# A change to a kernel

A Trainium2 kernel in raw Bass. Each change is traced through the code before it is run; then its result is given, and at the end why.

## The inputs

From the reference program:

~~~python
kernel_name = 'mk_audio_tower_d1_tok_audfeat256_r4_b17c08'
~~~

The reference program's inputs, by name, type and shape:

~~~text
x: float32 [32, 750, 64]
L0_tok_A_log: float32 [3, 64, 64]
L0_tok_D: float32 [3, 64]
L0_tok_W_dbc: float32 [3, 129, 64]
L0_tok_W_dt: float32 [3, 64, 1]
L0_tok_b_dt: float32 [3, 64]
L0_attn_Wqkv: float32 [192, 64]
L0_attn_bqkv: float32 [192]
L0_attn_Wproj: float32 [64, 64]
L0_attn_bproj: float32 [64]
L0_attn_temperature: float32 [1, 8, 1, 1]
L0_ffn_gate_w: float32 [64, 16]
L0_ffn_gate_b: float32 [16]
L0_ffn_w1: float32 [16, 64, 128]
L0_ffn_w2: float32 [16, 64, 128]
L0_ffn_w3: float32 [16, 128, 64]
~~~

## The kernel

This version passes the check below. Parts that the changes do not touch are left out, as marked.

~~~python
from contextlib import ExitStack
import concourse.bass as bass
from concourse import mybir
ALU = mybir.AluOpType
ACT = mybir.ActivationFunctionType
AXX = mybir.AxisListType.X
F32 = mybir.dt.float32
F32R = mybir.dt.float32r
BF16 = mybir.dt.bfloat16
I32 = mybir.dt.int32
BATCH, SEQ, C = 32, 750, 64
GROUPS, NB = 2, 8
NS = 64
LAYERS = 3
LEN = [750, 375, 187]
CW = [375, 375, 374]
NC = [16, 8, 4]
PEEL = 4
EXP_ZERO = -104.0
LN_EPS = 1e-5
H, D = 8, 8
NT = 187
TP = 94
TOK = 2 * TP
TILES = 2 * NB
QUARTERS = NB // 2
QC = 2 * TOK
QU = 8
QKVW = 216
SETUP_V = 2
NE, TOPK, HID = 16, 2, 128
QUAD = 288
FEATS = QUAD + 72
FT, FTN = 120, 3
NORM_EPS = 1e-12
BIG_NEG = -3.0e38
def program(nc, a, out):
    SCALE = float(D) ** 0.25
    with ExitStack() as ctx:
        def sb(name, shape, dt=F32):
            return ctx.enter_context(nc.sbuf_tensor(name, shape, dt))
        def sem(name):
            return ctx.enter_context(nc.semaphore(name))
        pairs = [ctx.enter_context(nc.psum_tensor(f"pair{i}", [128, 2, 512], F32)) for i in range(4)]
        bank = [pairs[i // 2][:, i % 2, :] for i in range(8)]
        x0 = sb("x0", [128, NB * 750])
        big = sb("big", [128, 24000])
        Bn, Cn = big[:, 0:6000], big[:, 6000:12000]
        delta, u = big[:, 12000:18000], big[:, 18000:24000]
        xl = [x0[:, :], big[:, 3000:6000], big[:, 9000:9000 + NB * 187]]
        tmp = sb("tmp", [128, 3256])
# ... lines 52 to 54 left out
        blocks = sb("blocks", [128, 128])
# ... lines 56 to 67 left out
        A = sb("A", [128, LAYERS, NS])
        AT = sb("AT", [64, LAYERS, 128])
# ... lines 70 to 95 left out
        fastblk = sb("fastblk", [128, 128])
        onehot = sb("onehot", [128, NS])
        count = sb("count", [1, 1], I32)
        Aslot = sb("Aslot", [128, NS])
        def two(at, n):
            return [tmp[:, at + n * j:at + n * j + n] for j in range(2)]
        eT, rT, uT, lT = (two(750 * k, 375) for k in range(4))
        bcT, gT = two(0, 750), two(1500, 750)
        dA, hT = two(0, 750), two(1500, 750)
        sel = tmp[:, 3000:3128]
        def pick(at, rows, n, count=2):
            return [big[0:rows, at + n * j:at + n * j + n] for j in range(count)]
        qF, kF = (([t.rearrange("p (u f) -> p u f", f=FEATS) for t in pick(at, TP, QU * FEATS)])
# ... lines 109 to 125 left out
        S = LAYERS
# ... lines 127 to 131 left out
        zeroed = sem("zeroed")
        setup_v = sem("setup_v")
        setup_a = sem("setup_a")
        x_in = sem("x_in")
        projz = [sem(f"projz{i}") for i in range(S)]
        proj = [sem(f"proj{i}") for i in range(S)]
        evac = [sem(f"evac{i}") for i in range(S)]
# ... lines 139 to 147 left out
        dec_v = [sem(f"dec_v{i}") for i in range(S)]
        dec_p = [sem(f"dec_p{i}") for i in range(S)]
        bcd = [sem(f"bcd{i}") for i in range(S)]
        gsum = [sem(f"gsum{i}") for i in range(S)]
        ug = [sem(f"ug{i}") for i in range(S)]
        y0 = [sem(f"y0{i}") for i in range(S)]
        seld = [sem(f"seld{i}") for i in range(S)]
        bcast = [sem(f"bcast{i}") for i in range(S)]
        decay = [sem(f"decay{i}") for i in range(S)]
        scan = [sem(f"scan{i}") for i in range(S)]
        hc = [sem(f"hc{i}") for i in range(S)]
        ysum = [sem(f"ysum{i}") for i in range(S)]
        pooled = sem("pooled")
# ... lines 161 to 184 left out
        out_v = sem("out_v")
# ... lines 186 to 204 left out
        PARAMS, LATER = 16 * len(first), 16 * len(later)
        KU = [n // 2 for n in NC]
        STEP = [3, 3, 5]
        DECV, DECP = 10, 3
        Q, LN = QUARTERS, 2 * QUARTERS
        NRV, NRA, GTN = 5, 3, 23
        FF = NE * 2
        FCH = QUARTERS
        def col(t, c, w):
            return t[:, bass.ds(c * w, w)]
        def wait_alone(eng, sem, value):
            eng.wait_ge(sem, value)
            eng.sem_inc(waited, 1)
        def over_slots(eng, skip, work):
            n = eng.value_load(count[0:1, 0:1], min_val=0, max_val=NS)
            with eng.Fori(0, PEEL) as s:
                with eng.If(n > s):
                    work(s)
                with eng.Else():
                    skip(s, 1)
            with eng.If(n > PEEL):
                with eng.Fori(PEEL, NS) as s:
                    work(s)
            with eng.Else():
                skip(PEEL, NS - PEEL)
            eng.nop()
        block = ctx.enter_context(nc.Block())
        @block.sync
        def _(sp):
            sp.sem_inc(out_d, 16)
            sp.dma_start(x0[:, :], a["x"][:, 0, :]).then_inc(x_in, 16)
            sp.wait_ge(zeroed, 2)
            for dst, src in later:
                sp.dma_start(dst, src).then_inc(later_in, 16)
            with sp.Fori(0, GROUPS) as g:
                with sp.If(g < 1):
                    sp.wait_ge(pooled, g * 3 + 1)
                    for i, name in enumerate(("w1", "w2")):
                        for k in range(2):
                            sp.dma_start(x0[64 * k:64 * k + 64, 2048 * i:2048 * i + 2048], a[name]).then_inc(staged, 16)
                    sp.wait_ge(split_v, 2)
                with sp.Else():
                    sp.nop()
                with sp.If(g < GROUPS - 1):
                    sp.wait_ge(pooled, g * 3 + 1)
                    sp.dma_start(x0[:, :], a["x"][:, 1, :]).then_inc(x_in, 16)
                with sp.Else():
                    sp.nop()
                with sp.Fori(0, FCH) as j:
                    sp.wait_ge(out_v, g * FCH + j + 2)
                    sp.dma_start(out[:, bass.ds((g * FCH + j) * 2, 2), :],
                                 resid[:, bass.ds(j * 2 * TOK, 2 * TOK)].rearrange("p (b t) -> p b t", b=2)[:, :, 0:NT]
                                 ).then_inc(out_d, 16)
            sp.wait_ge(out_d, 16 * (FCH * GROUPS + 1))
        @block.tensor
        def _(pe):
            for i in range(S):
                pe.sem_inc(gsum[i], 2)
                pe.sem_inc(bcast[i], KU[i])
            pe.sem_inc(at_p, 2)
            pe.sem_inc(down_p, 4)
            def scan_layer(g, l):
                n, w, U, x = NC[l], CW[l], KU[l], xl[l]
                if l:
                    wait_alone(pe, pooled, g * 3 + l)
                else:
                    wait_alone(pe, x_in, g * 16 + 16)
                with pe.Fori(0, n // 2) as i:
                    for k in range(2):
                        c = i * 2 + k
                        pe.wait_ge(relud[l], g * n + c + 1)
                        pe.matmul(bank[4 + k][:, 0:w], wZ[:, l, :], col(x, c, w), start=True, stop=True)\
                            .then_inc(projz[l], 1)
                        pe.wait_ge(evac[l], g * n + c + 1)
                        pe.matmul(bank[k][:, 0:w], wB[:, l, :], col(x, c, w), start=True, stop=True)
                        pe.matmul(bank[2 + k][:, 0:w], wC[:, l, :], col(x, c, w), start=True, stop=True)\
                            .then_inc(proj[l], 1)
                pe.wait_ge(dec_v[l], g * DECV + 2)
                pe.transpose(bank[6][:, 0:128], amax2[:, :, :].rearrange("p a n -> p (a n)"), ident[:, :])\
                    .then_inc(dec_p[l], 1)
                pe.wait_ge(dec_v[l], g * DECV + 5)
                pe.matmul(bank[6][:, 128:129], tri[:, :], slow[:, :], start=True, stop=True)
                pe.matmul(bank[6][0:1, 130:131], slow[0:64, :], ones64[:, :], start=True, stop=True)\
                    .then_inc(dec_p[l], 1)
                pe.wait_ge(dec_v[l], g * DECV + 9)
                pe.matmul(bank[6][:, 256:256 + NS], AT[:, l, :], onehot[0:64, :], start=True, stop=True)\
                    .then_inc(dec_p[l], 1)
                wait_alone(pe, dec_v[l], g * DECV + 10)
                with pe.Fori(0, U // 2) as i:
                    for k in range(2):
                        q = i * 2 + k
                        pe.wait_ge(bcd[l], g * U + q + 1)
                        pe.wait_ge(ug[l], g * U + q + 1)
                        for b in range(2):
                            mm = pe.matmul(pairs[2 + k][:, b, 0:w], fastblk[:, :], bcT[k][:, w * b:w * b + w],
                                           start=True, stop=True)
                        mm.then_inc(gsum[l], 1)
                wait_alone(pe, ug[l], g * U + U + 2)
                def work(s):
                    wait_alone(pe, seld[l], (g * NS + s) + 2)
                    with pe.Fori(0, U // 2) as i:
                        for k in range(2):
                            q = i * 2 + k
                            pe.wait_ge(hc[l], (g * NS + s) * U + q + 1)
                            for b in range(2):
                                pe.matmul(pairs[k][:, b, 0:w], sel, col(Bn, q * 2 + b, w), start=True, stop=True)
                            for b in range(2):
                                mm = pe.matmul(pairs[2 + k][:, b, 0:w], sel, col(Cn, q * 2 + b, w), start=True, stop=True)
                            mm.then_inc(bcast[l], 1)
                def skip(s, m):
                    pe.wait_ge(bcast[l], (g * NS + s) * U + U)
                    pe.sem_inc(bcast[l], m * U)
                over_slots(pe, skip, work)
            def attention(g):
                def center(r, m, dst):
                    pe.matmul(dst[:, 0:QC], centering[:, :], resid[:, QC * r:QC * r + QC], start=True, stop=True)\
                        .then_inc(cen_p, 1)
                def variance(r, m, dst):
                    pe.wait_ge(csq_a, g * LN + m + 1)
                    pe.matmul(dst[:, 0:QC], averaging[:, :], sqT[r % 2], start=True, stop=True).then_inc(var_p, 1)
                def project_qkv(r):
                    for i in range(4 * r, 4 * r + 4):
                        pe.wait_ge(qkv_v, g * TILES + i + 1)
                        pe.matmul(bank[i % 4][0:TP, 0:384], xn[r][:, TP * (i % 4):TP * (i % 4) + TP], wqkv[:, :],
                                  start=True, stop=True).then_inc(qkv_p, 1)
                def moments(n):
                    r = n // 2
# ... lines 332 to 359 left out
                def attend(n):
                    pe.wait_ge(kv_v, g * NB + n + 3)
                    pe.wait_ge(qt_a, g * FTN * NB + FTN * n + FTN + 2)
                    pe.wait_ge(att_v, g * NB + n + 1)
                    for k in range(2):
                        for f in range(FTN):
                            for b in range(2):
                                mm = pe.matmul(bank[4 + n % 2][64 * b:64 * b + 64, TOK * k:TOK * k + TOK],
                                               kvm[n % 2][:, k, FTN * b + f, :], qT[n % 2][:, f, TOK * b:TOK * b + TOK],
                                               start=(f == 0), stop=(f == FTN - 1))
                    mm.then_inc(at_p, 1)
                def project(r):
                    pe.wait_ge(att_v, g * NB + 2 * r + 4)
                    pe.wait_ge(lo_v, (g * Q + r) * 2) if r else None
                    pe.matmul(bank[6][:, 0:QC], wproj[:, :], attT[r % 2], start=True, stop=True).then_inc(pr_p, 1)
                def gates(r):
                    for t in range(4):
                        mm = pe.matmul(bank[6][0:TP, 2 * NE * t:2 * NE * t + 2 * NE], xn[Q + r][:, TP * t:TP * t + TP],
                                       gatew[:, :], start=True, stop=True)
                    mm.then_inc(gt_p, 1)
                def duplicate(r, b, dst):
                    for k in range(2):
                        mm = pe.matmul(dst[64 * k:64 * k + 64, 0:QC], ident[:, 64 * b:64 * b + 64], xn[Q + r],
                                       start=True, stop=True)
                    mm.then_inc(dup_p, 1)
                def dispatch_transposed(r):
                    pe.wait_ge(gt_v, (g * Q + r) * GTN + GTN)
                    for t in range(4):
                        mm = pe.transpose(dispatchT[:, TP * t:TP * t + TP],
                                          d3[:, r % 2, 2 * t:2 * t + 2, :].rearrange("p b e -> p (b e)"),
                                          identb[0:TP, 0:TP])
                    mm.then_inc(dt_p, 1)
                pe.wait_ge(later_in, LATER)
                pe.wait_ge(pooled, g * 3 + 3)
                for r in range(0, Q, 2):
                    for i in (r, r + 1):
                        pe.wait_ge(xn_v, g * LN + i - 1) if r else None
                        center(i, i, bank[4 + i % 2])
                    if r:
# ... lines 399 to 435 left out
            def experts(g):
                pe.wait_ge(split_v, 2)
                wait_alone(pe, dt_a, g * Q + Q)
                with pe.Fori(0, FCH) as j:
# ... lines 440 to 442 left out
                    def up(e, b, hi, lo, dst, signal):
                        cols = slice(HID * e, HID * e + HID)
                        pe.matmul(dst, hi[:, cols], xj[b], start=True, stop=False)
                        pe.matmul(dst, lo[:, cols], xj[b], start=False, stop=True).then_inc(signal, 1)
                    def down(e):
                        for b in range(2):
                            i = 2 * e + b
                            pe.wait_ge(hid_v, step0 + i + 3)
                            pe.matmul(bank[6][64 * b:64 * b + 64, 0:2 * TOK], w3[:, e, :], hidT[i % 4],
                                      start=(e == 0), stop=(e == NE - 1)).then_inc(down_p, 1)
                    for e in range(NE):
# ... lines 454 to 456 left out
                        for b in range(2):
                            pe.wait_ge(sd_v, step0 + 2 * e + b + 1)
                            c = NE * b + e
                            pe.matmul(bank[4 + b][:, 0:2 * TOK], dsel[:, c:c + 1].to_broadcast([96, 128]), dj,
                                      start=True, stop=True).then_inc(dw_p, 1)
                        for b in range(2):
                            pe.wait_ge(hid_v, step0 + 2 * e + b + 1)
                            up(e, b, w2h, w2l, bank[2 + b][:, 0:2 * TOK], h2_p)
                        if e == 1:
                            pe.wait_ge(out_v, g * FCH + j + 1)
                        if e:
                            down(e - 1)
                    down(NE - 1)
            pe.wait_ge(params_in, PARAMS)
            pe.wait_ge(setup_v, SETUP_V)
            with pe.Fori(0, GROUPS) as g:
                pe.wait_ge(out_v, g * FCH + 1)
                for l in range(S):
                    scan_layer(g, l)
                attention(g)
                experts(g)
        @block.scalar
        def _(act):
# ... lines 480 to 485 left out
            def scan_layer(g, l):
                n, w, U = NC[l], CW[l], KU[l]
                act.preload_act_table_set("natural_log_exp_and_others")
                with act.Fori(0, n // 2) as i:
                    for k in range(2):
                        c = i * 2 + k
                        act.wait_ge(projz[l], g * n + c + 1)
                        act.wait_ge(corr[l], g * n + c + 1)
                        act.activation(eT[k][:, 0:w], bank[4 + k][:, 0:w], ACT.Abs, bias=bdt[:, l:l + 1])\
                            .then_inc(absd[l], 1)
                        wait_alone(act, proj[l], g * n + c + 1)
                        act.activation(col(Bn, c, w), bank[k][:, 0:w], ACT.Copy)
                        act.activation(col(Cn, c, w), bank[2 + k][:, 0:w], ACT.Copy).then_inc(evac[l], 1)
                        act.wait_ge(absd[l], g * n + c + 1)
                        act.wait_ge(dlt[l], g * n + c + 1)
                        act.activation(eT[k][:, 0:w], eT[k][:, 0:w], ACT.Exp, scale=-1.0).then_inc(expd[l], 1)
                        act.wait_ge(expd[l], g * n + c + 1)
                        act.activation(lT[k][:, 0:w], eT[k][:, 0:w], ACT.Ln, bias=1.0).then_inc(lnd[l], 1)
                act.wait_ge(dec_v[l], g * DECV + 10)
                wait_alone(act, y0[l], g * U + U)
                def work(s):
                    wait_alone(act, bcast[l], (g * NS + s) * U + U)
                    act.activation(sel, blocks[:, :], ACT.Copy, scale=onehot[:, bass.ds(s, 1)]).then_inc(seld[l], 1)
                    with act.Fori(0, U // 2) as i:
                        for k in range(2):
                            q = i * 2 + k
                            wait_alone(act, scan[l], ((g * NS + s) * U + q + 1) * STEP[l])
                            act.activation(dA[k][:, 0:2 * w], col(delta, q, 2 * w), ACT.Exp,
                                           scale=Aslot[:, bass.ds(s, 1)]).then_inc(decay[l], 1)
                def skip(s, m):
                    act.wait_ge(decay[l], (g * NS + s) * U + 2)
                    act.sem_inc(seld[l], m)
                    act.sem_inc(decay[l], m * U)
                over_slots(act, skip, work)
            def attention(g):
                def squares(r, m, src):
                    act.wait_ge(cen_p, g * LN + m + 1)
                    act.activation(sqT[r % 2], src[:, 0:QC], ACT.Square).then_inc(csq_a, 1)
                def deviation(r, m, src):
                    act.wait_ge(var_p, g * LN + m + 1)
                    act.activation(xn[m], src[:, 0:QC], ACT.Ln, bias=eps[:, :]).then_inc(dev_a, 1)
                    act.wait_ge(dev_a, (g * LN + m) * 2 + 1)
                    act.activation(xn[m], xn[m], ACT.Exp, scale=-0.5).then_inc(dev_a, 1)
                def qk_squares(r):
                    act.wait_ge(qkv_v, g * TILES + 4 * r + 8)
                    act.wait_ge(nrm_v, (g * Q + r - 1) * NRV + 1) if r else None
                    act.activation(sq.rearrange("p (u k c) -> p u k c", k=2, c=64),
                                   qkv[:, QU * r:QU * r + QU, 0:144].rearrange("p u (k c) -> p u k c", k=2)[:, :, :, 0:64],
                                   ACT.Square).then_inc(nrm_a, 1)
                def qk_norms(r):
                    act.wait_ge(nrm_v, (g * Q + r) * NRV + 2)
                    act.activation(norm[r], norm[r], ACT.Ln).then_inc(nrm_a, 1)
                    act.wait_ge(nrm_a, (g * Q + r) * NRA + 2)
                    act.activation(norm[r], norm[r], ACT.Exp, scale=-0.5).then_inc(nrm_a, 1)
                def linear(r):
                    act.wait_ge(nrm_v, (g * Q + r) * NRV + NRV)
                    act.wait_ge(ones_g, g + 1)
                    units = slice(QU * r, QU * r + QU)
                    act.wait_ge(qt_p, (g * NB + 2 * r - 2) * FTN) if r > 1 else None
                    act.activation(qF[r % 2][:, :, QUAD:FEATS], qkv[:, units, 0:72], ACT.Copy).then_inc(lin_a, 1)
                    act.wait_ge(kv_p, g * NB + 2 * r - 2) if r > 1 else None
                    act.activation(kF[r % 2][:, :, QUAD:FEATS], qkv[:, units, 72:144], ACT.Copy).then_inc(lin_a, 1)
                def q_features(n):
                    act.wait_ge(at_p, g * NB + n + 1)
                    for f in range(FTN):
                        t = FTN * n + f
                        act.wait_ge(qt_p, g * FTN * NB + t + 1)
                        act.activation(qT[n % 2][:, f, :], bank[2 + t % 2][0:FT, 0:QC], ACT.Copy).then_inc(qt_a, 1)
                def reciprocal(n):
                    r = n // 2
                    act.wait_ge(pr_p, g * Q + r - 1) if r > 1 else None
                    act.wait_ge(at_p, g * NB + n + 3)
                    dst = attT[r % 2][:, TOK * (n % 2):TOK * (n % 2) + TOK]
                    act.activation(dst, bank[4 + n % 2][:, TOK:2 * TOK], ACT.Ln).then_inc(rec_a, 1)
                    act.wait_ge(rec_a, (g * NB + n) * 2 + 1)
                    act.activation(dst, dst, ACT.Exp, scale=-1.0).then_inc(rec_a, 1)
                def high(r, b, src):
                    act.wait_ge(dup_p, (g * Q + r) * 2 + b + 1)
                    act.activation(xs[:, b, QC * r:QC * r + QC], src[:, 0:QC], ACT.Copy).then_inc(hi_a, 1)
                def dispatch_transposed(r):
                    act.wait_ge(dt_p, g * Q + r + 1)
                    act.activation(d3T[:, QC * r:QC * r + QC], dispatchT, ACT.Copy)\
                        .then_inc(dt_a, 1)
# ... lines 569 to 611 left out
            def experts(g):
                act.preload_act_table(ACT.Silu)
                with act.Fori(0, FCH) as j:
                    step0 = (g * FCH + j) * FF
                    for i in range(FF):
                        act.wait_ge(h1_p, step0 + i + 1)
                        act.wait_ge(sd_v, step0 + i + 1)
                        act.activation(sT[i % 2], bank[i % 2][:, 0:2 * TOK], ACT.Silu).then_inc(silu_a, 1)
# ... lines 620 to 632 left out
        def _(v):
# ... lines 634 to 673 left out
            def split_experts():
                v.wait_ge(staged, 64)
                v.tensor_copy(w1h[:, :], x0[:, 0:2048])
                v.tensor_copy(w2h[:, :], x0[:, 2048:4096]).then_inc(split_v, 1)
                v.wait_ge(split_v, 1)
                v.tensor_tensor(w1l[:, :], x0[:, 0:2048], w1h[:, :].bitcast(F32), ALU.subtract)
                v.tensor_tensor(w2l[:, :], x0[:, 2048:4096], w2h[:, :].bitcast(F32), ALU.subtract).then_inc(split_v, 1)
            def scan_layer(g, l):
                n, w, U, x = NC[l], CW[l], KU[l], xl[l]
                def relu(c, k):
                    v.wait_ge(absd[l], g * n + c + 1)
                    v.tensor_scalar(rT[k][:, 0:w], bank[4 + k][:, 0:w], bdt[:, l:l + 1], 0.0, ALU.add, ALU.max)\
                        .then_inc(relud[l], 1)
# ... lines 687 to 706 left out
                def then(ins, last=True):
                    if last:
                        step[0] += 1
                        ins.then_inc(dec_v[l], 1)
                        v.wait_ge(dec_v[l], g * DECV + step[0])
# ... lines 712 to 724 left out
                v.wait_ge(dec_p[l], g * DECP + 3)
                v.tensor_copy(Aslot[:, :], bank[6][:, 256:256 + NS]).then_inc(dec_v[l], 1)
                assert step[0] == DECV - 1
                with v.Fori(0, U // 2) as i:
                    for k in range(2):
                        q = i * 2 + k
                        v.wait_ge(gsum[l], g * U + q + 3)
                        v.tensor_tensor(gT[k][:, 0:2 * w].rearrange("p (b t) -> p b t", b=2), pairs[2 + k][:, :, 0:w],
                                        col(u, q, 2 * w).rearrange("p (b t) -> p b t", b=2), ALU.mult).then_inc(ug[l], 1)
                        v.wait_ge(ug[l], g * U + q + 3)
                        y = col(x, q, 2 * w)
                        v.scalar_tensor_tensor(y, y, dskip[:, l:l + 1], gT[k][:, 0:2 * w], ALU.mult, ALU.add)\
                            .then_inc(y0[l], 1)
                def work(s):
                    with v.Fori(0, U // 2) as i:
                        for k in range(2):
                            q = i * 2 + k
                            unit = (g * NS + s) * U + q
                            h = hT[k]
                            v.wait_ge(bcast[l], unit + 1 + U)
                            bu = pairs[k][:, :, 0:w]
                            v.tensor_tensor(bu, bu, col(u, q, 2 * w).rearrange("p (b t) -> p b t", b=2), ALU.mult)\
                                .then_inc(scan[l], 1)
                            v.wait_ge(decay[l], unit + 3)
                            v.wait_ge(ysum[l], unit + 1)
                            parts = STEP[l] - 1
                            m = 2 * w // parts
                            for p in range(parts):
                                v.wait_ge(scan[l], (unit + 2) * STEP[l] + (1 + p if l == 0 else 1))
                                b, off = divmod(p * m, w)
                                first = h[:, p * m - 1:p * m] if l == 0 and p else 0.0
                                v.tensor_tensor_scan(h[:, p * m:p * m + m], dA[k][:, p * m:p * m + m],
                                                     pairs[k][:, b, off:off + m], first, ALU.mult, ALU.add)\
                                    .then_inc(scan[l], 1)
                            v.wait_ge(scan[l], (unit + 3) * STEP[l])
                            h2 = h[:, 0:2 * w].rearrange("p (b t) -> p b t", b=2)
                            v.tensor_tensor(h2, h2, pairs[2 + k][:, :, 0:w], ALU.mult).then_inc(hc[l], 1)
                def skip(s, m):
                    v.wait_ge(hc[l], (g * NS + s) * U + 2)
                    v.sem_inc(scan[l], m * U * STEP[l])
                    v.sem_inc(hc[l], m * U)
                over_slots(v, skip, work)
                v.wait_ge(ysum[l], (g + 1) * NS * U + 2)
                v.wait_ge(y0[l], g * U + U)
                if l < S - 1:
                    L2 = LEN[l + 1]
                    y = x.rearrange("p (b t) -> p b t", b=NB)[:, :, 0:2 * L2].rearrange("p b (t k) -> p b t k", k=2)
                    v.tensor_tensor(xl[l + 1].rearrange("p (b t) -> p b t", b=NB), y[:, :, :, 0], y[:, :, :, 1], ALU.add)\
                        .then_inc(pooled, 1)
                else:
                    v.wait_ge(out_d, g * FCH * 16 + 16)
                    v.tensor_copy(resid[:, :].rearrange("p (b t) -> p b t", b=NB)[:, :, 0:NT],
                                  x.rearrange("p (b t) -> p b t", b=NB)).then_inc(pooled, 1)
            def bc(t, m):
                return t.unsqueeze(len(t.shape)).to_broadcast(list(t.shape) + [m])
            def over(t, m, at):
                shape = list(t.shape)
                shape.insert(at, m)
                return t.unsqueeze(at).to_broadcast(shape)
            def attention(g):
                def normalize(r, m, src):
                    v.wait_ge(dev_a, (g * LN + m) * 2 + 2)
                    v.tensor_tensor(xn[m], src[:, 0:QC], xn[m], ALU.mult).then_inc(xn_v, 1)
                def qkv_bias(r):
                    for i in range(4 * r, 4 * r + 4):
                        v.wait_ge(qkv_p, g * TILES + i + 1)
                        dst = qkv[:, 2 * i:2 * i + 2, :].rearrange("p b (k c) -> p b k c", c=72)[:, :, :, 0:64]
                        v.tensor_tensor(dst, bank[i % 4][0:TP, 0:384].rearrange("p (b k c) -> p b k c", b=2, k=3),
                                        bqkv[0:TP, :].rearrange("p (b k c) -> p b k c", b=2, k=3), ALU.add)\
                            .then_inc(qkv_v, 1)
                def norm_step(r, i, ins):
                    ins.then_inc(nrm_v, 1)
                    v.wait_ge(nrm_v, (g * Q + r) * NRV + i)
                def qk_sums(r):
                    v.wait_ge(nrm_a, (g * Q + r) * NRA + 1)
                    norm_step(r, 1, v.tensor_reduce(norm[r].rearrange("p u h -> p (u h)"),
                                                    sq.rearrange("p (n d) -> p n d", d=D), AXX, ALU.add))
                    norm_step(r, 2, v.tensor_tensor(norm[r], norm[r], over(floor[0:TP, :], QU, 1), ALU.max))
                def heads(r, at):
                    return qkv[:, QU * r:QU * r + QU, at:at + 64].rearrange("p u (h d) -> p u h d", d=D)
                def qk_scale(r):
                    v.wait_ge(nrm_a, (g * Q + r) * NRA + 3)
                    norm_step(r, 3, v.tensor_tensor(norm[r], norm[r], over(fscale[0:TP, :], QU, 1), ALU.mult))
                    norm_step(r, 4, v.tensor_tensor(heads(r, 72), heads(r, 72), bc(norm[r][:, :, 8:16], D), ALU.mult))
                    norm_step(r, 5, v.tensor_tensor(heads(r, 0), heads(r, 0), bc(norm[r][:, :, 0:8], D), ALU.mult))
                def q_products(r):
                    v.wait_ge(qt_p, (g * NB + 2 * r - 2) * FTN) if r > 1 else None
                    products(v, qF[r % 2], heads(r, 0)).then_inc(qf_v, 1)
                def moments(n):
                    v.wait_ge(kv_p, g * NB + n + 1)
                    v.wait_ge(at_p, g * NB + n + 1)
                    src = bank[n % 2][0:FT, 0:2 * FTN * 65].rearrange("p (f c) -> p f c", c=65)
                    v.tensor_tensor(kvm[n % 2][:, 0], src[:, :, 1:65], featw[:, :, :], ALU.mult)
                    v.tensor_tensor(kvm[n % 2][:, 1], src[:, :, 0:1].to_broadcast([FT, 2 * FTN, 64]), featw[:, :, :],
                                    ALU.mult).then_inc(kv_v, 1)
                def attend(n):
                    v.wait_ge(rec_a, (g * NB + n) * 2 + 2)
                    dst = attT[n // 2 % 2][:, TOK * (n % 2):TOK * (n % 2) + TOK]
                    v.tensor_tensor(dst, bank[4 + n % 2][:, 0:TOK], dst, ALU.mult).then_inc(att_v, 1)
                def low(r, b, src):
                    v.wait_ge(hi_a, (g * Q + r) * 2 + b + 1)
                    dst = xs[64:128, b, QC * r:QC * r + QC]
                    v.tensor_tensor(dst, src[64:128, 0:QC], dst.bitcast(F32), ALU.subtract).then_inc(lo_v, 1)
# ... lines 828 to 872 left out
                def then(ins):
                    step[0] += 1
                    ins.then_inc(gt_v, 1)
                    v.wait_ge(gt_v, (g * Q + r) * GTN + step[0])
# ... lines 877 to 882 left out
                def first_of(src, top, dst):
                    then(v.tensor_tensor(eq, src, bc(top, NE), ALU.is_equal))
                    then(v.tensor_tensor(eq, eq, over(ridx[0:TP, :], QU, 1), ALU.mult))
                    then(v.tensor_reduce(first, eq, AXX, ALU.max))
                    then(v.tensor_tensor(dst, eq, bc(first, NE), ALU.is_equal))
# ... lines 888 to 893 left out
                def finish():
                    v.wait_ge(gt_a, g * Q + r + 1)
                    then(v.tensor_tensor(lg, lg, mask, ALU.mult))
                    then(v.tensor_reduce(den, lg, AXX, ALU.add))
                    then(v.reciprocal(den, den))
                    then(v.tensor_tensor(lg, lg, bc(den, NE), ALU.mult))
                    then(v.tensor_copy(d[:, :, 0:16], lg))
                    then(v.tensor_tensor(lg, lg, d[:, :, 0:16], ALU.subtract))
                    then(v.tensor_copy(d[:, :, 16:32], lg))
                    then(v.tensor_tensor(lg, lg, d[:, :, 16:32], ALU.subtract))
                    v.tensor_copy(d[:, :, 32:48], lg).then_inc(gt_v, 1)
                    assert step[0] == GTN - 1
# ... lines 906 to 933 left out
        def _(pool):
            for i in range(S):
                pool.sem_inc(ysum[i], 2)
            def scan_layer(g, l):
                n, w, U, x = NC[l], CW[l], KU[l], xl[l]
                with pool.Fori(0, n // 2) as i:
                    for k in range(2):
                        c = i * 2 + k
                        wait_alone(pool, expd[l], g * n + c + 1)
                        pool.tensor_scalar(uT[k][:, 0:w], eT[k][:, 0:w], 1.0, 1.0, ALU.mult, ALU.add).then_inc(onep[l], 1)
                        pool.wait_ge(relud[l], g * n + c + 3)
                        pool.wait_ge(lnd[l], g * n + c + 1)
                        pool.tensor_tensor(lT[k][:, 0:w], lT[k][:, 0:w], rT[k][:, 0:w], ALU.add).then_inc(wsum[l], 1)
                wait_alone(pool, dlt[l], g * n + n + 2)
                with pool.Fori(0, U // 2) as i:
                    for k in range(2):
                        q = i * 2 + k
                        pool.wait_ge(gsum[l], g * U + q + 1)
                        pool.tensor_tensor(bcT[k][:, 0:2 * w], col(Bn, q, 2 * w), col(Cn, q, 2 * w), ALU.mult)\
                            .then_inc(bcd[l], 1)
                wait_alone(pool, dec_v[l], g * DECV + 10)
                def work(s):
                    with pool.Fori(0, U // 2) as i:
                        for k in range(2):
                            q = i * 2 + k
                            unit = (g * NS + s) * U + q
                            pool.wait_ge(hc[l], unit + 3)
                            pool.wait_ge(ysum[l], unit + 2)
                            y = col(x, q, 2 * w)
                            pool.tensor_tensor(y, y, hT[k][:, 0:2 * w], ALU.add).then_inc(ysum[l], 1)
                def skip(s, m):
                    pool.wait_ge(ysum[l], (g * NS + s) * U + 2)
                    pool.sem_inc(ysum[l], m * U)
                over_slots(pool, skip, work)
            def attention(g):
                wait_alone(pool, pooled, g * 3 + 3)
                pool.memset(qkv[:, :, 64:72], 1.0)
                pool.memset(qkv[:, :, 136:144], 1.0).then_inc(ones_g, 1)
                for r in range(Q):
                    k4 = qkv[:, QU * r:QU * r + QU, 72:136].rearrange("p u (h d) -> p u h d", d=D)
                    pool.wait_ge(nrm_v, (g * Q + r) * NRV + 4)
                    if r > 1:
                        pool.wait_ge(kv_p, g * NB + 2 * r - 2)
                    products(pool, kF[r % 2], k4).then_inc(kf_g, 1)
            with pool.Fori(0, GROUPS) as g:
                for l in range(S):
                    scan_layer(g, l)
                attention(g)
def products(eng, dst, t):
    at = 0
    for k in range(D):
        m = D - k
        ins = eng.tensor_tensor(dst[:, :, at:at + H * m].rearrange("p u (h d) -> p u h d", d=m),
                                t[:, :, :, 0:m], t[:, :, :, k:D], ALU.mult)
        at += H * m
    return ins
def shape_constants():
# ... lines 991 to 995 left out
    def put(row, head, weight):
        featw[row, 8 * head:8 * head + 8] = weight
# ... lines 998 to 1013 left out
    tri[:64] = np.tile((n[:, None] < n[None, :]).astype(f), (1, 2))
    return {
        "ident": np.eye(128, dtype=f), "blocks": (half[:, None] == half[None, :]).astype(f), "tri": tri,
        "slotno": np.tile(np.arange(NS, dtype=f), (128, 1)), "ridx": np.tile(np.arange(NE, 0, -1, dtype=f), (128, 1)),
        "featw": np.tile(featw.reshape(FTN, FT, 64).transpose(1, 0, 2), (1, 2, 1)),
        "dsel": dsel.reshape(6 * NE, 2 * NE),
        "floor": np.tile(np.array([NORM_EPS ** 2 / D ** 0.5] * 8 + [NORM_EPS ** 2] * 8, f), (128, 1)),
# ... lines 1021 to 1023 left out
def laid_out(i):
    import numpy as np
    i = {k: np.asarray(x) for k, x in i.items()}
    def rows(x, n=128):
        return np.tile(x.reshape(1, -1), (n, 1))
# ... lines 1029 to 1031 left out
    a = {
# ... lines 1033 to 1035 left out
        "alog": np.tile(alog.transpose(1, 0, 2), (2, 1, 1)),
        "alogT": np.tile(alog.transpose(2, 0, 1), (1, 1, 2)),
        "dskip": np.tile(i["L0_tok_D"].T, (2, 1)), "bdt": np.tile(i["L0_tok_b_dt"].T, (2, 1)),
        "wqkv": i["L0_attn_Wqkv"].T, "bqkv": rows(np.tile(i["L0_attn_bqkv"], 2)),
        "wproj": i["L0_attn_Wproj"].T, "bproj": np.tile(i["L0_attn_bproj"][:, None], (2, 1)),
# ... lines 1041 to 1046 left out
def kernel(**inputs):
# ... lines 1048 to 1052 left out
    a = {k[3:]: nc.dram_tensor(k, x.shape, mybir.dt.from_np(x.dtype), kind="ExternalInput").ap()
         for k, x in arrays.items()}
    out = nc.dram_tensor("out", (128, 16, NT), F32, kind="ExternalOutput").ap()
# ... lines 1056 to 1060 left out
~~~

## The check

Each version is built for the chip and then run in the instruction-level simulator with its race detector on. The run must end, and the outputs must be finite and agree with the reference within bounds. A version can fail by a data race, a semaphore race, a deadlock, NaN or inf, wrong values, a read of memory that it has not written, or a refusal by the build. The simulator fills memory that was never written with NaN and refuses most reads of bytes that still belong to an earlier tile.

## Change 1, to the kernel above

~~~diff
--- before.py
+++ after.py
@@ -102,7 +102,7 @@
         eT, rT, uT, lT = (two(750 * k, 375) for k in range(4))
         bcT, gT = two(0, 750), two(1500, 750)
         dA, hT = two(0, 750), two(1500, 750)
-        sel = tmp[:, 3000:3128]
+        sel = two(3000, 128)
         def pick(at, rows, n, count=2):
             return [big[0:rows, at + n * j:at + n * j + n] for j in range(count)]
         qF, kF = (([t.rearrange("p (u f) -> p u f", f=FEATS) for t in pick(at, TP, QU * FEATS)])
@@ -205,6 +205,8 @@
         PARAMS, LATER = 16 * len(first), 16 * len(later)
         KU = [n // 2 for n in NC]
         STEP = [3, 3, 5]
+        PARTS = 4
+        POOLED = 2 * PARTS + 1
         DECV, DECP = 10, 3
         Q, LN = QUARTERS, 2 * QUARTERS
         NRV, NRA, GTN = 5, 3, 23
@@ -217,14 +219,17 @@
             eng.sem_inc(waited, 1)
         def over_slots(eng, skip, work):
             n = eng.value_load(count[0:1, 0:1], min_val=0, max_val=NS)
-            with eng.Fori(0, PEEL) as s:
-                with eng.If(n > s):
-                    work(s)
-                with eng.Else():
-                    skip(s, 1)
+            with eng.Fori(0, PEEL // 2) as i:
+                for k in range(2):
+                    s = i * 2 + k
+                    with eng.If(n > s):
+                        work(s, k)
+                    with eng.Else():
+                        skip(s, 1)
             with eng.If(n > PEEL):
-                with eng.Fori(PEEL, NS) as s:
-                    work(s)
+                with eng.Fori(PEEL // 2, NS // 2) as i:
+                    for k in range(2):
+                        work(i * 2 + k, k)
             with eng.Else():
                 skip(PEEL, NS - PEEL)
             eng.nop()
@@ -232,13 +237,17 @@
         @block.sync
         def _(sp):
             sp.sem_inc(out_d, 16)
-            sp.dma_start(x0[:, :], a["x"][:, 0, :]).then_inc(x_in, 16)
+            def load(g):
+                with sp.Fori(0, NC[0]) as c:
+                    sp.dma_start(x0[:, bass.ds(c * CW[0], CW[0])], a["x"][:, g, bass.ds(c * CW[0], CW[0])])\
+                        .then_inc(x_in, 16)
+            load(0)
             sp.wait_ge(zeroed, 2)
             for dst, src in later:
                 sp.dma_start(dst, src).then_inc(later_in, 16)
             with sp.Fori(0, GROUPS) as g:
                 with sp.If(g < 1):
-                    sp.wait_ge(pooled, g * 3 + 1)
+                    sp.wait_ge(pooled, g * POOLED + PARTS)
                     for i, name in enumerate(("w1", "w2")):
                         for k in range(2):
                             sp.dma_start(x0[64 * k:64 * k + 64, 2048 * i:2048 * i + 2048], a[name]).then_inc(staged, 16)
@@ -246,8 +255,8 @@
                 with sp.Else():
                     sp.nop()
                 with sp.If(g < GROUPS - 1):
-                    sp.wait_ge(pooled, g * 3 + 1)
-                    sp.dma_start(x0[:, :], a["x"][:, 1, :]).then_inc(x_in, 16)
+                    sp.wait_ge(pooled, g * POOLED + PARTS)
+                    load(1)
                 with sp.Else():
                     sp.nop()
                 with sp.Fori(0, FCH) as j:
@@ -260,18 +269,19 @@
         def _(pe):
             for i in range(S):
                 pe.sem_inc(gsum[i], 2)
-                pe.sem_inc(bcast[i], KU[i])
+                pe.sem_inc(bcast[i], 2 * KU[i])
             pe.sem_inc(at_p, 2)
             pe.sem_inc(down_p, 4)
             def scan_layer(g, l):
                 n, w, U, x = NC[l], CW[l], KU[l], xl[l]
-                if l:
-                    wait_alone(pe, pooled, g * 3 + l)
-                else:
-                    wait_alone(pe, x_in, g * 16 + 16)
                 with pe.Fori(0, n // 2) as i:
+                    if l:
+                        m = PARTS * 2 // n
+                        wait_alone(pe, pooled, g * POOLED + i * m + (PARTS * (l - 1) + m))
                     for k in range(2):
                         c = i * 2 + k
+                        if l == 0:
+                            wait_alone(pe, x_in, (g * n + c) * 16 + 16)
                         pe.wait_ge(relud[l], g * n + c + 1)
                         pe.matmul(bank[4 + k][:, 0:w], wZ[:, l, :], col(x, c, w), start=True, stop=True)\
                             .then_inc(projz[l], 1)
@@ -286,33 +296,40 @@
                 pe.matmul(bank[6][:, 128:129], tri[:, :], slow[:, :], start=True, stop=True)
                 pe.matmul(bank[6][0:1, 130:131], slow[0:64, :], ones64[:, :], start=True, stop=True)\
                     .then_inc(dec_p[l], 1)
+                def fast_sum(q, k):
+                    pe.wait_ge(bcd[l], g * U + q + 1)
+                    pe.wait_ge(ug[l], g * U + q + 1)
+                    for b in range(2):
+                        mm = pe.matmul(pairs[2 + k][:, b, 0:w], fastblk[:, :], bcT[k][:, w * b:w * b + w],
+                                       start=True, stop=True)
+                    mm.then_inc(gsum[l], 1)
+                pe.wait_ge(dec_v[l], g * DECV + 6)
+                fast_sum(0, 0)
                 pe.wait_ge(dec_v[l], g * DECV + 9)
                 pe.matmul(bank[6][:, 256:256 + NS], AT[:, l, :], onehot[0:64, :], start=True, stop=True)\
                     .then_inc(dec_p[l], 1)
                 wait_alone(pe, dec_v[l], g * DECV + 10)
-                with pe.Fori(0, U // 2) as i:
-                    for k in range(2):
-                        q = i * 2 + k
-                        pe.wait_ge(bcd[l], g * U + q + 1)
-                        pe.wait_ge(ug[l], g * U + q + 1)
-                        for b in range(2):
-                            mm = pe.matmul(pairs[2 + k][:, b, 0:w], fastblk[:, :], bcT[k][:, w * b:w * b + w],
-                                           start=True, stop=True)
-                        mm.then_inc(gsum[l], 1)
+                fast_sum(1, 1)
+                if U > 2:
+                    with pe.Fori(1, U // 2) as i:
+                        for k in range(2):
+                            fast_sum(i * 2 + k, k)
                 wait_alone(pe, ug[l], g * U + U + 2)
-                def work(s):
+                def work(s, j):
                     wait_alone(pe, seld[l], (g * NS + s) + 2)
                     with pe.Fori(0, U // 2) as i:
                         for k in range(2):
                             q = i * 2 + k
-                            pe.wait_ge(hc[l], (g * NS + s) * U + q + 1)
+                            unit = (g * NS + s) * U + q
+                            pe.wait_ge(scan[l], (unit - k) * STEP[l] + 2 + (STEP[l] - 1) * (k + 1))
                             for b in range(2):
-                                pe.matmul(pairs[k][:, b, 0:w], sel, col(Bn, q * 2 + b, w), start=True, stop=True)
+                                pe.matmul(pairs[k][:, b, 0:w], sel[j], col(Bn, q * 2 + b, w), start=True, stop=True)
+                            pe.wait_ge(hc[l], unit + 1)
                             for b in range(2):
-                                mm = pe.matmul(pairs[2 + k][:, b, 0:w], sel, col(Cn, q * 2 + b, w), start=True, stop=True)
+                                mm = pe.matmul(pairs[2 + k][:, b, 0:w], sel[j], col(Cn, q * 2 + b, w), start=True, stop=True)
                             mm.then_inc(bcast[l], 1)
                 def skip(s, m):
-                    pe.wait_ge(bcast[l], (g * NS + s) * U + U)
+                    pe.wait_ge(bcast[l], (g * NS + s) * U + 2 * U)
                     pe.sem_inc(bcast[l], m * U)
                 over_slots(pe, skip, work)
             def attention(g):
@@ -390,7 +407,7 @@
                                           identb[0:TP, 0:TP])
                     mm.then_inc(dt_p, 1)
                 pe.wait_ge(later_in, LATER)
-                pe.wait_ge(pooled, g * 3 + 3)
+                pe.wait_ge(pooled, g * POOLED + POOLED)
                 for r in range(0, Q, 2):
                     for i in (r, r + 1):
                         pe.wait_ge(xn_v, g * LN + i - 1) if r else None
@@ -503,13 +520,13 @@
                         act.activation(lT[k][:, 0:w], eT[k][:, 0:w], ACT.Ln, bias=1.0).then_inc(lnd[l], 1)
                 act.wait_ge(dec_v[l], g * DECV + 10)
                 wait_alone(act, y0[l], g * U + U)
-                def work(s):
+                def work(s, j):
                     wait_alone(act, bcast[l], (g * NS + s) * U + U)
-                    act.activation(sel, blocks[:, :], ACT.Copy, scale=onehot[:, bass.ds(s, 1)]).then_inc(seld[l], 1)
+                    act.activation(sel[j], blocks[:, :], ACT.Copy, scale=onehot[:, bass.ds(s, 1)]).then_inc(seld[l], 1)
                     with act.Fori(0, U // 2) as i:
                         for k in range(2):
                             q = i * 2 + k
-                            wait_alone(act, scan[l], ((g * NS + s) * U + q + 1) * STEP[l])
+                            wait_alone(act, scan[l], ((g * NS + s) * U + q - k) * STEP[l] + 2 + (STEP[l] - 1) * (k + 1))
                             act.activation(dA[k][:, 0:2 * w], col(delta, q, 2 * w), ACT.Exp,
                                            scale=Aslot[:, bass.ds(s, 1)]).then_inc(decay[l], 1)
                 def skip(s, m):
@@ -735,28 +752,29 @@
                         y = col(x, q, 2 * w)
                         v.scalar_tensor_tensor(y, y, dskip[:, l:l + 1], gT[k][:, 0:2 * w], ALU.mult, ALU.add)\
                             .then_inc(y0[l], 1)
-                def work(s):
+                def work(s, j):
+                    parts = STEP[l] - 1
+                    m = 2 * w // parts
                     with v.Fori(0, U // 2) as i:
+                        unit = (g * NS + s) * U + i * 2
                         for k in range(2):
-                            q = i * 2 + k
-                            unit = (g * NS + s) * U + q
+                            v.wait_ge(bcast[l], unit + (k + 1 + 2 * U))
+                            bu = pairs[k][:, :, 0:w]
+                            uq = col(u, i * 2 + k, 2 * w).rearrange("p (b t) -> p b t", b=2)
+                            v.tensor_tensor(bu, bu, uq, ALU.mult).then_inc(scan[l], 1)
+                        for k in range(2):
                             h = hT[k]
-                            v.wait_ge(bcast[l], unit + 1 + U)
-                            bu = pairs[k][:, :, 0:w]
-                            v.tensor_tensor(bu, bu, col(u, q, 2 * w).rearrange("p (b t) -> p b t", b=2), ALU.mult)\
-                                .then_inc(scan[l], 1)
-                            v.wait_ge(decay[l], unit + 3)
-                            v.wait_ge(ysum[l], unit + 1)
-                            parts = STEP[l] - 1
-                            m = 2 * w // parts
+                            v.wait_ge(decay[l], unit + (k + 3))
+                            v.wait_ge(ysum[l], unit + (k + 1))
+                            counted = (unit + 2) * STEP[l] + (2 + parts * k)
                             for p in range(parts):
-                                v.wait_ge(scan[l], (unit + 2) * STEP[l] + (1 + p if l == 0 else 1))
+                                v.wait_ge(scan[l], counted + (p if l == 0 else 0))
                                 b, off = divmod(p * m, w)
                                 first = h[:, p * m - 1:p * m] if l == 0 and p else 0.0
                                 v.tensor_tensor_scan(h[:, p * m:p * m + m], dA[k][:, p * m:p * m + m],
                                                      pairs[k][:, b, off:off + m], first, ALU.mult, ALU.add)\
                                     .then_inc(scan[l], 1)
-                            v.wait_ge(scan[l], (unit + 3) * STEP[l])
+                            v.wait_ge(scan[l], counted + parts)
                             h2 = h[:, 0:2 * w].rearrange("p (b t) -> p b t", b=2)
                             v.tensor_tensor(h2, h2, pairs[2 + k][:, :, 0:w], ALU.mult).then_inc(hc[l], 1)
                 def skip(s, m):
@@ -769,8 +787,10 @@
                 if l < S - 1:
                     L2 = LEN[l + 1]
                     y = x.rearrange("p (b t) -> p b t", b=NB)[:, :, 0:2 * L2].rearrange("p b (t k) -> p b t k", k=2)
-                    v.tensor_tensor(xl[l + 1].rearrange("p (b t) -> p b t", b=NB), y[:, :, :, 0], y[:, :, :, 1], ALU.add)\
-                        .then_inc(pooled, 1)
+                    for b in range(0, NB, NB // PARTS):
+                        items = slice(b, b + NB // PARTS)
+                        v.tensor_tensor(xl[l + 1].rearrange("p (b t) -> p b t", b=NB)[:, items],
+                                        y[:, items, :, 0], y[:, items, :, 1], ALU.add).then_inc(pooled, 1)
                 else:
                     v.wait_ge(out_d, g * FCH * 16 + 16)
                     v.tensor_copy(resid[:, :].rearrange("p (b t) -> p b t", b=NB)[:, :, 0:NT],
@@ -952,7 +972,7 @@
                         pool.tensor_tensor(bcT[k][:, 0:2 * w], col(Bn, q, 2 * w), col(Cn, q, 2 * w), ALU.mult)\
                             .then_inc(bcd[l], 1)
                 wait_alone(pool, dec_v[l], g * DECV + 10)
-                def work(s):
+                def work(s, j):
                     with pool.Fori(0, U // 2) as i:
                         for k in range(2):
                             q = i * 2 + k
@@ -966,7 +986,7 @@
                     pool.sem_inc(ysum[l], m * U)
                 over_slots(pool, skip, work)
             def attention(g):
-                wait_alone(pool, pooled, g * 3 + 3)
+                wait_alone(pool, pooled, g * POOLED + POOLED)
                 pool.memset(qkv[:, :, 64:72], 1.0)
                 pool.memset(qkv[:, :, 136:144], 1.0).then_inc(ones_g, 1)
                 for r in range(Q):
~~~

### Trace

1. The hunks in order:
 - `sel` becomes `two(3000, 128)`, covering tmp columns 3000:3128 and 3128:3256.
 - New constants are `PARTS = 4` and `POOLED = 9`.
 - `over_slots` walks slots in pairs and hands `work(s, k)` a parity.
 - `load(g)` replaces one x0 DMA by 16 chunk DMAs, all on `x_in`. The SP thresholds on `pooled` change.
 - PE: the `bcast` pre-increment becomes 2U, with per-part `pooled` waits and per-chunk `x_in` waits. `fast_sum(0, 0)` moves forward to `dec_v` 6. `work` gets a `scan` wait, then an `hc` wait.
 - ACT: `sel[j]` and a new `scan` threshold.
 - DVE: both products come first, then the scans. Pooling is split in four.
 - Pool: `work(s, j)` and the new `pooled` threshold.

2. Does `sel` fit? tmp is `[128, 3256]` and 3000 + 2*128 = 3256. The printed views end at 3000, so the second half fits exactly. Other tmp aliases in the omitted lines cannot be judged.

3. Slot coverage: the peeled loop has i = 0, 1, giving s = 0..3. The tail `Fori(PEEL // 2, NS // 2)` has i = 2..31, giving s = 4..63. Every slot occurs once, and j = s mod 2. The skip of 60 matches the 60 tail slots.

4. Can ACT overwrite a `sel` half that PE still reads? With the 2U pre-increment, the ACT wait `(g * NS + s) * U + U` means (s-1)*U units are done, so slot s-2 is complete. That slot was the last user of the same half. For s = 0 the wait U is already met; for s = 2 with U = 8 the wait is 24, which is 16 + 8, slot 0 done. DVE waits `unit + (k + 1 + 2 * U)`, which is the increment of its own unit. The PE skip waits for 2U + s*U, all of its earlier increments. This closes.

5. `scan` arithmetic: the old DVE wait `(unit + 2) * STEP + 1` after one product implies a pre-increment of 2*STEP (that line is omitted). For l = 0, STEP is 3 and parts is 2. The first pair starts at 6; the products give 8. The k = 0 scans wait 8 and 9 and end at 10; the k = 1 scans wait 10 and 11 and end at 12. The next pair starts at 12, equal to (2+2)*3. For l = 2, STEP is 5: 10, products 12, scans to 16 and then 20. The totals agree, and the chained scan for l = 0 still waits for its predecessor.

6. May PE overwrite `pairs[k]` too early? Its wait is P*STEP + 2 + parts*(k+1), with P the base of the pair. For P = 2, l = 0 that is 10 for k = 0 and 12 for k = 1, exactly the ends of the previous pair's scans. At P = 0 the values are 4 and 6, met by the initial 6. `pairs[2 + k]` waits for `hc` unit+1; with an initial 2 that is unit-2 finished. PE on banks 0/1 while DVE scans banks 2/3 uses different banks. The last pair, P = 6, follows the same formula. Closed.

7. `dA[k]` uses the same threshold in ACT, so its previous scan has finished. DVE waits `decay` unit+k+3, the current unit. `hT[k]` waits `ysum` unit+k+1, and the printed pre-increment 2 makes that unit+k-2 accumulated. Is there a cycle? PE needs earlier scans, `hc` and this slot's `seld`, DVE needs PE and ACT of this unit, Pool needs this unit's `hc`. No cycle appears.

8. Early `fast_sum(0, 0)`: it writes banks 4 and 5 and reads `fastblk` and `bcT[0]`. `bcd` orders `bcT[0]`, and Pool reaches it after `dlt`. The concurrent decision work on bank 6 is in a different bank. Whether `fastblk` is complete at `dec_v` 6 lies in omitted lines 712-724, so it is not judged. Then `fast_sum(1, 1)` and `Fori(1, U // 2)` cover units 1..U-1; for U = 2 the loop is omitted.

9. Split pooling: layer 1 has n = 8 and m = 1, so PE waits 1, 2, 3, 4. Part i holds items 2i and 2i+1, which are chunks 2i and 2i+1 at w = 375. Layer 2 has n = 4 and m = 2, so PE waits 6 and 8. Its 374-column chunks 0 and 1 are items 0..3, parts 5 and 6. Does early evacuation hit unfinished pooling? Layer 1 writes big 0:3000 and 6000:9000 while DVE writes 3000:6000. Layer 2 writes 0:1496 and 6000:7496 while pooling reads 3000:6000 and writes 9000:10496. These are disjoint. Each group totals 4 + 4 + 1 = 9, which matches the SP, PE and Pool thresholds.

10. The x0 reload waits for `PARTS`, so all reads of x0 by the first pooling are finished. For g = 0 the staged weights are also split before `load(1)`, through `split_v` 2. No overwrite is found.

11. Does one chunk's count identify that chunk? `load` issues `sp.dma_start(x0[:, bass.ds(c * CW[0], CW[0])], ...)` 16 times with `.then_inc(x_in, 16)` and no wait between. PE does `wait_alone(pe, x_in, (g * n + c) * 16 + 16)` for every chunk. With g = 0 and c = 0 the threshold is 16, while DMAs 0, 1, 2 and more may be in flight. The Trainium skill's DMA page says that a DMA runs on up to 16 engines finishing independently, each adding 1. It also says that two in-flight DMAs sharing a semaphore can satisfy such a threshold before the earlier one has landed.

12. By hand: fifteen engines finish chunk 0, giving 15, and one of them also finishes its share of chunk 1, giving 16. PE passes and reads columns 0:375 with the sixteenth engine's partitions still missing. A middle trip, c = 7, waits 128 and can be met by increments of chunks 8 and up. Only c = 15, threshold 256, needs every increment of the group. In group 1, c = 0 waits 272 with the same ambiguity.

13. Does the queue close it? All the DMAs are issued by SP, but the same page says that completion is not FIFO per issuing engine. `relud`, `evac` and `projz` order compute only, and SP waits for none of them between chunks. The old code had one DMA per group, the second issued after `pooled`, so its thresholds 16 and 32 were exact. `later_in`, by contrast, is awaited at its full total `LATER`. This suspicion stays open.

14. The slot pipelining and pooling counts hold. The certain structural fault is intermediate waits on `x_in`, which increments of different DMAs can meet; the stale read of x0 is its consequence. It occurs at the first projection, before any scan. The forecast is a semaphore race, with remaining doubt over how the checker orders DMAs of one queue and over the omitted `fastblk` step.

Verdict before the run: it fails with a semaphore race (chance of passing: 24 in 100).

### Result

The version failed with a semaphore race.

~~~text
SemaphoreRace: PE (I-201) waits for semaphore $108 x_in >= 16, which can be met by SP (I-64) (incremented it to 16) and also by SP (I-64) (incremented it to 256): on hardware the wait may pass after either.
~~~

## Trying a fix

Steps 11 to 13 found this: PE's first wait, `x_in` >= 16, can be met by chunk increments anywhere up to 256, because SP issues all sixteen without waiting. Each chunk must land before the next may count; a wait in `load` supplies that for both calls.

~~~diff
--- before.py
+++ after.py
@@ -242,4 +242,5 @@
                     sp.dma_start(x0[:, bass.ds(c * CW[0], CW[0])], a["x"][:, g, bass.ds(c * CW[0], CW[0])])\
                         .then_inc(x_in, 16)
+                    sp.wait_ge(x_in, (c + g * NC[0]) * 16 + 16)
             load(0)
             sp.wait_ge(zeroed, 2)
~~~

Every increment beyond a PE threshold now comes from a DMA issued after SP saw that whole threshold, so it is ordered after the counted ones. SP's waits run 16 to 256, then 272 to 512, matching PE. Only one chunk is in flight, and no new semaphore is needed. SP waits for nothing but its own DMA, so no cycle arises. The omitted `fastblk` step and the new scan order may still hide a second fault. Chance of passing: 77 in 100.

The patched version passed the check.

The run confirms that the added wait removes the race in simulation; the patched version was not run on a chip. It cures the fault with more order than needed: no two chunk loads overlap, and SP reaches the `later` loads, and in group 0 the stores, only after all sixteen chunks of the load before them have landed. "SP waits for nothing but its own DMA" holds of the added wait alone; SP also waits for `zeroed`, `pooled`, `split_v` and `out_v`.

## Why change 1 failed

The deciding rule comes from the Trainium skill's DMA page: each of up to 16 engines adds 1 separately, so a later in-flight DMA can fill an earlier one's threshold. On a chip the wait could then pass with part of chunk 0 not landed, and the matmul may read stale `x0`; that was not run. In the original kernel, one DMA per group, the second behind `pooled`, kept each count exact.

The trace in hindsight. The forecast before the first run was right. Steps 11 and 12 decided it, and step 13 rightly refused queue order as protection.

Steps 5 and 8 leaned on left-out lines: the initial `scan` count, inferred from the old wait, and the readiness of `fastblk` at `dec_v` 6. Step 2 left other `tmp` aliases open. The patched version keeps the early `fast_sum(0, 0)`, both `sel` halves and the `scan` thresholds as they are, and the check raises none of these doubts there. It settles nothing about a chip.

To carry over. When one DMA is split into several that share a semaphore, check whether each intermediate threshold can be filled by a later transfer already in flight. A count identifies what has landed if it is the full total of all the transfers that can have been issued on that semaphore when the wait passes, if each in-flight transfer has its own semaphore, or if the next transfer is issued only after the count is reached.
